# A change to a kernel

A Trainium2 kernel in raw Bass. Each change is traced through the code before it is run; then its result is given, and at the end why.

## The inputs

From the reference program:

~~~python
kernel_name = 'mk_flamingo_gated_d1_seqx_r4_d8d570'
~~~

The reference program's inputs, by name, type and shape:

~~~text
x: float32 [32, 256, 256]
ctx_1024: float32 [32, 77, 256]
mask_BxS2_if0: int32 [32, 77]
g_xattn: float32 [1]
g_ffn: float32 [1]
L0_xattn_W: float32 [256, 256]
L0_xattn_b: float32 [256]
L0_ffn_w_in: float32 [1024, 256]
L0_ffn_w_out: float32 [256, 512]
L0_ffn_w1: float32 [1024, 256]
L0_ffn_w2: float32 [8, 256, 512]
L0_ffn_wg: float32 [2, 256]
L0_ffn_we: float32 [8, 256]
L0_ffn_gb: float32 [2]
L0_ffn_eb: float32 [8]
~~~

## The kernel

This version passes the check below. Parts that the changes do not touch are left out, as marked.

~~~python
from contextlib import ExitStack
import concourse.bass as bass
from concourse import mybir
F = mybir.dt.float32
R = mybir.dt.float32r
BF = mybir.dt.bfloat16
I32 = mybir.dt.int32
ALU = mybir.AluOpType
ACT = mybir.ActivationFunctionType
AX = mybir.AxisListType.X
P = 128
NB, S, D, K = 32, 256, 256, 77
# ... lines 13 to 16 left out
NE = 8
# ... lines 18 to 21 left out
NT = NB * S
NC = 12
NTILE = 76
NG = NTILE // 4
NPAD = 96
NCH = NB // 2
MK0 = 19
CLR = 16 * 9
DCON = {n: i + 1 for i, n in enumerate(
    "idb ks0 kb0 ones rec pre_zero pre zero_row va_zero va_one wgh0 lb0 tgh brow pbias crow kcol".split())}
# ... lines 32 to 37 stand in the diff
    return sum(j for _, j, _ in ROUTES[:r])
def phase_one():
    order = []
# ... lines 41 to 49 stand in the diff
                at["r"], at["k"] = r + 1, 0
    order += [("load_x", 0, 0), ("load_x", 1, 0), ("load_kv", 0, 0), ("own", 0, 0), ("moments", 0, 0),
              ("masks", 0, 0)]
    for i in range(NB + 3):
        slots = [[] for _ in range(12)]
        def put(b, stages):
            if 0 <= b < NB:
# ... lines 57 to 71 left out
        if i % 2 == 0 and i + 2 < NB:
            slots[8].append(("load_kv", i // 2 + 1, 0))
        for slot in range(12):
            for name, b, k in slots[slot]:
                order.append((name, b, k))
                if name == "logitsT":
# ... lines 78 to 92 stand in the diff
            order.append(("weights", 0, 0))
# ... lines 94 to 126 stand in the diff
            "dcon klo mom0 mom1 xTl pad mx mhi mlo rden att aTl x1 n2 x2l LG u f res sl rv rdif rsub rcc roh rslot rrec "
# ... lines 128 to 134 stand in the diff
        y2 = y.rearrange("n (k d) -> (n k) d", k=2)
        tab = nc.dram_tensor("tab_dram", (NC * NT + NPAD * P, 4), F, kind="Internal").ap()
        ps = ctx.enter_context(nc.psum_tensor("ps", [P, 8, 512], F))
        bank_of, user, turn = {}, [None] * 8, {"P": 0, "S": 0, "F": 0, "B": 0}
        def freed(use):
            kind, n, k = use
            return {
                "xT": lambda: (s["xTl"], n + 1), "mm": lambda: (s["mx"], 4 * n + k + 1), "mT": lambda: (s["mT"], n + 1),
                "sc": lambda: (s["P"], 4 * n + k + 1), "val": lambda: (s["OT"], 2 * n + k + 1),
                "O": lambda: (s["att"], n + 1), "aT": lambda: (s["aTl"], n + 1), "pj": lambda: (s["x1"], n + 1),
                "x2T": lambda: (s["x2l"], n + 1), "lg": lambda: (s["lgT"], n + 1), "lgt": lambda: (s["LG"], n + 1),
                "ha": lambda: (s["u"], 4 * n + k + 1), "hb": lambda: (s["f"], 4 * n + k + 1),
                "so": lambda: (s["res"], 2 * n + k + 1), "rank": lambda: (s["roh"], n + 1),
                "T1": lambda: (s["nt"], 3), "T2": lambda: (s["en"], 1), "T3": lambda: (s["ei"], 2),
                "z": lambda: (s["z2l"], 2 * n + k + 1), "ha2": lambda: (s["u2"], 4 * n + k + 1),
                "hb2": lambda: (s["f2"], 4 * n + k + 1), "ex": lambda: (s["acc1"], 2 * n + k + 1),
            }[kind]()
        def take(ring, *use):
            first, count, wide = {"P": (0, 2, 2), "S": (4, 2, 1), "F": (6, 2, 1), "B": (0, 8, 1)}[ring]
            i = first + wide * (turn[ring] % count)
            turn[ring] += 1
            bank_of[use] = ps[:, i:i + 2, :] if wide == 2 else ps[:, i, :]
            before = user[i]
            user[i:i + wide] = [use] * wide
            return bank_of[use], freed(before) if before else (s["dcon"], DCON["idb"])
        def sbs(c):
# ... lines 161 to 169 stand in the diff
        gx = sb("gx", [P, 2])
        tg = sb("tg", [P, 3])
        used = {}
        def carve(rows, shape, of=w2a):
# ... lines 174 to 184 left out
        sb = sbs(ph1)
# ... lines 186 to 200 left out
        first = sb("first", [P, 2, K], BF)
# ... lines 202 to 228 left out
        res = sb("res", [P, 2, 2, D])
        x1 = sb("x1", [P, 5, 2, D])
# ... lines 231 to 267 left out
        slot = sb("slot", [P, 8], I32)
        stage = Pt[:, :, :].rearrange("p h s -> p (h s)")
# ... lines 270 to 273 left out
        win_s = stage[:, 0:2048].rearrange("p (c n) -> p c n", c=2)
        wout_s = stage[:, 2048:3072].rearrange("p (c n) -> p c n", c=4)
        wt_s = stage[:, 3072:3584].rearrange("p (c n) -> p c n", c=2)
        att_f = att[:, :, :, :].rearrange("p t h d -> p t (h d)")
        w2v = w2a[:, :].rearrange("p (e f h d) -> p e f h d", e=NE, f=4, h=2)
        rt = stage[:, 3680:3680 + 4 * NTILE].rearrange("p (k c) -> p k c", c=4)
# ... lines 280 to 286 stand in the diff
        sb = sbs(ph2)
        w1h = sb("w1h", [P, 2, 1024], R)
        w1l = sb("w1l", [P, 2, 1024], R)
        yt = [sb(f"yt{k}", [P, 4, 512]) for k in range(3)]
        ot = sb("ot", [P, 8, D])
        gl2 = sb("gl2", [P, 2, 4, 512], R)
        z2h = sb("z2h", [P, 2, 2, 512], R)
        z2l = sb("z2l", [P, 2, 2, 512], R)
        tt2 = sb("tt2", [P, 512])
        uu2 = sb("uu2", [P, 512])
        gf2 = sb("gf2", [P, 2, 512])
# ... lines 298 to 317 stand in the diff
            e.dma_start(gx[:, 0:1], A["g_xattn"].partition_broadcast(P)).then_inc(s["cst"], 16)
            e.dma_start(gx[:, 1:2], A["g_ffn"].partition_broadcast(P)).then_inc(s["cst"], 16)
            e.dma_start(wgf[:, :, 0:2], A["wgT"].rearrange("(c p) n -> p c n", p=P)).then_inc(s["cst"], 16)
            e.dma_start(wgf[:, :, 2:10], A["weT"].rearrange("(c p) n -> p c n", p=P)).then_inc(s["cst"], 16)
            e.dma_start(io[:, :], A["io12"].partition_broadcast(P)).then_inc(s["cst"], 16)
            for n in range(2):
                e.dma_start(mk_s[n], A["mask_BxS2_if0"][MK0 * n:(MK0, NB)[n], :].partition_broadcast(P)).then_inc(
                    s["mk"], 16)
# ... lines 326 to 343 stand in the diff
                    at = e.value_load(ti[0:1, k:k + 1], min_val=0, max_val=(NC * NT) // P + NTILE - 1)
                    e.dma_start(rt[:, k, :], tab.rearrange("(k p) c -> k p c", p=P)[bass.ds(at, 1), :, :].rearrange(
                        "o p c -> (o p) c")).then_inc(chunks(c)[0], 16)
            for stage_, b, k in order:
                h = b % 2
                if stage_ == "load_x":
                    if b >= 2:
                        e.wait_ge(s["xn"], b - 1)
                    e.dma_start(xt[:, h, :, :], A["x"][b].rearrange("(t p) d -> p t d", p=P)).then_inc(
                        s[f"xi{h}"], 16)
                elif stage_ == "own":
                    e.dma_start(own, A["own"]).then_inc(s["own"], 16)
                elif stage_ == "load_kv":
                    if b >= 1:
                        e.wait_ge(s["klo"], b)
                    e.dma_start(kf[:, :, :], A["ctxT"][b].rearrange("p (a k) -> p a k", k=K)).then_inc(
# ... lines 360 to 364 left out
                elif stage_ == "kv":
# ... lines 366 to 375 left out
                    for r, t in enumerate((khi, klo, khi)):
                        for j in range(2):
                            o = 32 * r + 16 * j
                            dst = Kst[o:o + 16, h, j, :, :, :].rearrange("p q a k -> p (q a k)")
                            e.dma_start(dst.bitcast(F), t[64 * j:64 * j + 64, :, :].bitcast(F)).then_inc(s[f"kd{h}"], 16)
                elif stage_ == "queries":
# ... lines 382 to 384 left out
                    for r, t in enumerate((xTh, xTh, xTl)):
                        dst = Xs[32 * r:32 * r + 32, h, :, :, :].rearrange("p q c t -> p (q c t)")
                        e.dma_start(dst.bitcast(F), t[:, h, :, :].bitcast(F)).then_inc(s[f"xs{h}"], 16)
                elif stage_ == "maxT":
                    e.wait_ge(s["mT"], b + 1)
                    e.dma_start(Xs[96:KR, h, :, :, :].rearrange("p q c t -> p (q c t)").bitcast(F), mT[:, h, :].bitcast(F)).then_inc(s[f"mt{h}"], 16)
                elif stage_ == "load_x1":
                    if b == 0:
                        e.wait_ge(s["ks1"], 2)
                    if b >= 5:
                        e.wait_ge(s["res"], b - 4)
                    e.dma_start(x1[:, b % 5, :, :], A["x"][b].rearrange("(t p) d -> p t d", p=P)).then_inc(s[f"xr{b % 5}"], 16)
                elif stage_ == "norm2":
# ... lines 398 to 404 stand in the diff
                    e.dma_start(y[n * S:(n + 1) * S, D:2 * D].rearrange("(t p) d -> p t d", p=P), res[:, hb, :, :]).then_inc(
                        s[f"yr{hb}"], 16)
                elif stage_ == "weights":
                    e.wait_ge(s["dcon"], DCON["lb0"])
                    e.dma_start(lbias[0:2, :], A["L0_ffn_gb"].rearrange("(n a) -> n a", a=1)).then_inc(s["lb"], 16)
                    e.dma_start(lbias[2:10, :], A["L0_ffn_eb"].rearrange("(n a) -> n a", a=1)).then_inc(s["lb"], 16)
                    e.wait_ge(s["dcon"], DCON["zero_row"])
                    e.dma_start(y[NT:NT + 1, :], res[0:1, 0, :, :].rearrange("p t d -> p (t d)")).then_inc(s["clr"], 16)
                    for n in range(NB - 4, NB):
                        e.dma_start(y[n * S:(n + 1) * S, D:2 * D].rearrange("(t p) d -> p t d", p=P), res[:, 0, :, :]).then_inc(
                            s["clr"], 16)
                elif stage_ == "clear":
# ... lines 417 to 441 stand in the diff
                e.wait_ge(s[f"o{o}"], 16 * len(range(o, NTILE, 8)))
        def tensor(e):
            for stage_, b, k in order:
                h = b % 2
                g, ks = b % G, (b // G) % 2
                if stage_ == "xT":
                    bk, (sem, v) = take("S", "xT", b, 0)
                    if b == 0:
                        e.wait_ge(s["gcon"], GCON["ident"])
                    e.wait_ge(sem, v)
# ... lines 452 to 462 left out
                    bk, (sem, v) = take("P", "mm", b, k)
# ... lines 464 to 475 left out
                    bk, (sem, v) = take("S", "mT", b, 0)
# ... lines 477 to 490 left out
                    pair, (sem, v) = take("P", "sc", b, k)
# ... lines 492 to 502 left out
                    bk, (sem, v) = take("S", "val", b, k)
# ... lines 504 to 515 left out
                    bk, (sem, v) = take("P", "O", b, 0)
# ... lines 517 to 522 left out
                    bk, (sem, v) = take("S", "aT", b, 0)
# ... lines 524 to 531 left out
                    bk, (sem, v) = take("S", "pj", b, 0)
# ... lines 533 to 545 left out
                    bk, (sem, v) = take("S", "x2T", b, 0)
# ... lines 547 to 555 left out
                    bk, (sem, v) = take("S", "lg", c, 0)
# ... lines 557 to 568 left out
                    bk, (sem, v) = take("S", "lgt", c, 0)
# ... lines 570 to 576 left out
                elif stage_ == "ffn" and k < 16:
                    fc, part = k // 4, k % 4
                    half = part // 2
# ... lines 580 to 591 left out
                    if cc == 1:
                        m.then_inc(s[("ha", "hb")[half]], 1)
                elif stage_ == "ffn":
                    hb, fc = (k - 16) // 4, k % 4
                    if fc == 0:
                        bk, (sem, v) = take(ffn_ring, "so", b, hb)
                        if b == 0:
                            e.wait_ge(s["sl"], 4)
                        e.wait_ge(sem, v)
                    if hb == 0:
                        e.wait_ge(s["gl"], 4 * b + fc + 1)
                    o = bank_of["so", b, hb][:, :].rearrange("p (t n) -> p t n", t=2)
                    for t in range(2):
                        at = hb * S + t * P
                        for n, (x, w) in enumerate(((gh, woh), (gh, wol), (gl, woh))):
                            m = e.matmul(o[:, t, :], x[:, fc, at:at + P], w[:, fc, :], start=fc == 0 and t == 0 and n == 0,
# ... lines 608 to 614 stand in the diff
                        e.wait_ge(s["gcon"], GCON["upb"])
                        e.wait_ge(s["dcon"], DCON["crow"])
                    e.wait_ge(sem, v)
                    e.wait_ge(s["rcc"], b + 1)
# ... lines 619 to 624 left out
                             carry[:, b % 2, :].unsqueeze(1).broadcast_to([P, J, NC]), start=False, stop=False,
                             skip_group_check=True)
                    e.matmul(bk[:, 0:J * NC], onesb[0:1, :], crow[:, 0:J * NC], start=False, stop=True,
                             skip_group_check=True).then_inc(s["rank"], 1)
                elif stage_ == "phase_two":
                    ffn_ring = "B"
                elif stage_ == "tiles":
                    bk, (sem, v) = take("B", ("T1", "T2", "T3")[k], 0, 0)
                    e.wait_ge(sem, v)
                    if k == 0:
                        e.wait_ge(s["rcc"], len(ROUTES))
                        e.matmul(bk[0:NC, 0:P], carry[:, len(ROUTES) % 2, :], onesb[:, :], start=True, stop=True).then_inc(s["T1"], 1)
                    elif k == 1:
                        e.wait_ge(s["nt"], 3)
                        e.matmul(bk[:, 0:NC], ntb[:, :], upb[0:NC, 1:NC + 1], start=True, stop=True).then_inc(s["T2"], 1)
                    else:
# ... lines 641 to 643 left out
                        m.then_inc(s["T3"], 1)
                if stage_ == "load_x" and b == 0:
                    ffn_ring = "F"
# ... lines 647 to 654 stand in the diff
                for t in range(2):
                    for cc in range(2):
                        m = e.transpose(o[:, cc, t * P:(t + 1) * P], yt[c % 3][:, 2 * t2 + t, cc * P:(cc + 1) * P], ident[:, :])
                m.then_inc(s["z"], 1)
            def hidden(c, fc):
                if fc == 0:
                    e.wait_ge(s["z2l"], 2 * c + 2)
                if c == 0:
                    e.wait_ge(s["wl"], fc + 1)
                for name, off in (("ha2", fc * P), ("hb2", 512 + fc * P)):
                    bk, (sem, v) = take("B", name, c, fc)
                    e.wait_ge(sem, v)
                    n = 0
                    for cc in range(2):
                        for w, x in ((w1h, z2h), (w1h, z2l), (w1l, z2h)):
                            m = e.matmul(bk[:, :], w[:, cc, off:off + P], x[:, c % 2, cc, :], start=n == 0, stop=n == 5)
                            n += 1
                    m.then_inc(s[name], 1)
            def experts(c, t):
# ... lines 674 to 680 stand in the diff
                    e.wait_ge(sem, v)
                    o = bk[:, :].rearrange("p (h d) -> p h d", h=2)
                    for fc in range(4):
# ... lines 684 to 688 left out
                        m = e.matmul(o[:, 0, :], gl2[:, c % 2, fc, t * P:(t + 1) * P],
                                     w2v[:, bass.ds(val, 1), fc, 0, :].rearrange("p o d -> p (o d)"),
                                     start=False, stop=fc == 3, skip_group_check=True)
                    m.then_inc(s["ex"], 1)
            trans(0, 0)
            trans(0, 1)
            for c in range(-1, NG):
# ... lines 696 to 714 stand in the diff
                    e.wait_ge(s[f"kf{h}"], 16 * (b // 2 + 1))
                    if b >= 1:
                        e.wait_ge(s[f"kb{1 - h}"], 64 * ((b - 1) // 2 + 1))
                        e.wait_ge(s[f"kd{1 - h}"], 96 * ((b - 1) // 2 + 1))
                    e.activation(khi[:, :, :], kf[:, :, :], ACT.Copy).then_inc(s["khi"], 1)
# ... lines 720 to 756 left out
                elif stage_ == "attT":
# ... lines 758 to 760 left out
                    e.activation(aTh[:, :, :], bank_of["aT", b, 0][:, :].rearrange("p (c t) -> p c t", c=2),
                                 ACT.Copy).then_inc(s["aTh"], 1)
                elif stage_ == "x2T":
# ... lines 764 to 768 left out
                    e.activation(x2h[:, c % 2, :, o:o + S], bank_of["x2T", b, 0][:, :].rearrange("p (c t) -> p c t", c=2),
                                 ACT.Copy).then_inc(s["x2h"], 1)
                elif stage_ == "logits":
                    c = b // 2
                    e.wait_ge(s["lg"], c + 1)
                    if c >= 1:
                        e.wait_ge(s["lgt"], c)
# ... lines 776 to 782 stand in the diff
                        e.wait_ge(s["ha"], n + 1)
                        if n >= 2:
                            e.wait_ge(s["f"], n - 1)
                        e.activation(tt[:, n % 2, :], bank_of["ha", b, fc][:, :], ACT.Tanh, scale=0.5).then_inc(s["t"], 1)
                    if 1 <= fc < 5 and part == 1:
# ... lines 788 to 791 left out
                        e.activation(gh[:, fc - 1, :], gf[:, n % 2, :], ACT.Copy).then_inc(s["gh"], 1)
                elif stage_ == "route" and k == R_EXP1:
                    J = ROUTES[b][1]
                    e.wait_ge(s["rdif"], b + 1)
                    e.activation(ng[:, 0:J], ng[:, 0:J], ACT.Exp).then_inc(s["re1"], 1)
                elif stage_ == "route" and k == R_EXP2:
                    J = ROUTES[b][1]
# ... lines 799 to 817 left out
            def trans(c, t2):
                e.wait_ge(s["z"], 2 * c + t2 + 1)
                if c >= 2 and t2 == 0:
                    e.wait_ge(s["hb2"], 4 * (c - 1))
                e.activation(z2h[:, c % 2, :, t2 * S:(t2 + 1) * S], bank_of["z", c, t2][:, :].rearrange(
                    "p (c t) -> p c t", c=2), ACT.Copy).then_inc(s["z2h"], 1)
            def hidden(c, fc):
                n = 4 * c + fc
                e.wait_ge(s["ha2"], n + 1)
                if n:
                    e.wait_ge(s["u2"], n)
                e.activation(tt2[:, :], bank_of["ha2", c, fc][:, :], ACT.Tanh, scale=0.5).then_inc(s["t2"], 1)
                e.wait_ge(s["f2"], n + 1)
                if c >= 2:
                    e.wait_ge(s["ex"], 8 * (c - 1))
                e.activation(gh2[:, c % 2, fc, :], gf2[:, fc % 2, :], ACT.Copy).then_inc(s["gh2"], 1)
            trans(0, 0)
            trans(0, 1)
            for c in range(-1, NG):
                for k in range(4):
# ... lines 838 to 847 stand in the diff
                    i = e.bn_stats(st[:, n, t, :], src[:, t, :])
                i.then_inc(s[f"mom{n}"], 1)
# ... lines 850 to 855 left out
            def route(r):
# ... lines 857 to 941 left out
                step(e.tensor_tensor(OHR[:, 0:J, :], bank_of["rank", r, 0][:, 0:J * NC].rearrange("p (j c) -> p j c", c=NC), oh,
                                     ALU.mult), "roh", r + 1)
# ... lines 944 to 968 left out
                step(e.tensor_reduce(rec[:, 0:J, 1:3], lh, AX, ALU.add), "rrec", r + 1)
                yield
# ... lines 971 to 979 stand in the diff
            e.tensor_copy(identb[:, :], ident[:, :]).then_inc(s["dcon"], 1)
            e.memset(Kst[0:96, :, :, :, :, :].bitcast(F), 0.0).then_inc(s["dcon"], 1)
            e.memset(Kbd[:, :, :, :, :, :].bitcast(F), 0.0).then_inc(s["dcon"], 1)
# ... lines 983 to 988 left out
            e.memset(pre.rearrange("p (n c) -> p n c", c=4)[:, :, 0:1].bitcast(I32), NT).then_inc(s["dcon"], 1)
            e.memset(res[:, 0, :, :], 0.0).then_inc(s["dcon"], 1)
# ... lines 991 to 993 left out
            e.memset(wgh[:, :, :].bitcast(F), 0.0).then_inc(s["dcon"], 1)
# ... lines 995 to 1005 left out
            for stage_, b, k in order:
# ... lines 1007 to 1070 left out
                elif stage_ == "x2T":
                    c, o = b // 2, (b % 2) * S
                    e.wait_ge(s["x2h"], b + 1)
                    low(x2l[:, c % 2, :, o:o + S], ("x2T", b, 0), x2h[:, c % 2, :, o:o + S]).then_inc(s["x2l"], 1)
                elif stage_ == "logitsT":
                    c = b // 2
                    e.wait_ge(s["lgt"], c + 1)
# ... lines 1078 to 1084 stand in the diff
                        e.wait_ge(s["t"], n + 1)
                        e.scalar_tensor_tensor(tt[:, n % 2, :], tt[:, n % 2, :], 1.0, bank_of["ha", b, fc][:, :], ALU.add,
                                               ALU.mult).then_inc(s["u"], 1)
                    elif part == 3:
                        n = 4 * b + fc
                        e.wait_ge(s["u"], n + 1)
                        e.wait_ge(s["hb"], n + 1)
# ... lines 1092 to 1098 stand in the diff
                    e.wait_ge(s["x1"], n + 1)
                    if n == 0:
                        e.wait_ge(s["clr"], CLR)
                    if b >= 1:
                        e.wait_ge(s[f"yr{hb}"], 16 * b)
                    e.scalar_tensor_tensor(res[:, hb, :, :], bank_of["so", b, hb][:, :].rearrange("p (t n) -> p t n", t=2),
                                           tg[:, 2:3], x1[:, n % 5, :, :], ALU.mult, ALU.add).then_inc(s["res"], 1)
# ... lines 1106 to 1109 left out
                elif stage_ == "weights":
                    for n, (lo, src, hi) in enumerate(((wgh[:, :, 10:20], wgf[:, :, :], wgh[:, :, 0:10]),
# ... lines 1112 to 1114 left out
                        e.tensor_tensor(lo, src, hi.bitcast(F), ALU.subtract).then_inc(s["sl"], 1)
                elif stage_ == "split":
                    split(b)
                elif stage_ == "tiles":
                    tiles(e, k)
            def trans(c, t2):
                e.wait_ge(s["z2h"], 2 * c + t2 + 1)
                if c >= 2 and t2 == 0:
                    e.wait_ge(s["hb2"], 4 * (c - 1))
                at = slice(t2 * S, (t2 + 1) * S)
                low(z2l[:, c % 2, :, at], ("z", c, t2), z2h[:, c % 2, :, at]).then_inc(s["z2l"], 1)
            def hidden(c, fc):
                n = 4 * c + fc
                e.wait_ge(s["t2"], n + 1)
                if n:
                    e.wait_ge(s["f2"], n)
                e.scalar_tensor_tensor(uu2[:, :], tt2[:, :], 1.0, bank_of["ha2", c, fc][:, :], ALU.add, ALU.mult).then_inc(s["u2"], 1)
                e.wait_ge(s["u2"], n + 1)
                e.wait_ge(s["hb2"], n + 1)
                if n >= 2:
                    e.wait_ge(s["gl2"], n - 1)
                e.tensor_tensor(gf2[:, fc % 2, :], uu2[:, :], bank_of["hb2", c, fc][:, :], ALU.mult).then_inc(s["f2"], 1)
            def experts(c, t):
# ... lines 1138 to 1144 left out
                if t % 2 == 0:
                    e.wait_ge(s[f"ly{c % 3}{t // 2}"], 32 * (c // 3 + 1))
                for n in range(2):
                    v = bank_of["ex", k, n][:, :].rearrange("p (h d) -> p h d", h=2)
                    e.wait_ge(s["ex"], 2 * k + n + 1)
                    if n:
                        e.wait_ge(s["acc1"], 2 * k + 1)
                    e.scalar_tensor_tensor(ot[:, o, :], v[:, 0, :], rt[:, k, 1 + n:2 + n],
                                           ot[:, o, :] if n else yt[c % 3][:, t, D:2 * D], ALU.mult, ALU.add).then_inc(s["acc0"], 1)
                    e.wait_ge(s["acc0"], 2 * k + n + 1)
                    e.scalar_tensor_tensor(ot[:, o, :], v[:, 1, :], rt[:, k, 1 + n:2 + n], ot[:, o, :],
                                           ALU.mult, ALU.add).then_inc(s["acc1"], 1)
            trans(0, 0)
            trans(0, 1)
            for c in range(-1, NG):
                for k in range(4):
# ... lines 1161 to 1170 stand in the diff
            if k == 0:
                e.wait_ge(s["T1"], 1)
                e.tensor_scalar(nti[:, 0, :], bank_of["T1", 0, 0][0:NC, 0:P], float(P - 1), None, ALU.add).then_inc(s["nt"], 1)
# ... lines 1174 to 1177 left out
            elif k == 1:
                en = bank_of["T2", 0, 0][:, 0:NC]
                e.wait_ge(s["T2"], 1)
# ... lines 1181 to 1185 left out
                e.tensor_reduce(tk[:, 4:5], past[:, :], AX, ALU.add).then_inc(s["tk"], 1)
                e.wait_ge(s["tk"], 3)
                e.scalar_tensor_tensor(tk[:, 5:6], tk[:, 4:5], float(NT // P), kcol[:, :], ALU.mult, ALU.add).then_inc(s["tk"], 1)
                e.wait_ge(s["tk"], 4)
                e.tensor_tensor(tk[:, 0:1], tk[:, 5:6], tk[:, 3:4], ALU.subtract).then_inc(s["tk"], 1)
# ... lines 1191 to 1193 left out
                e.tensor_reduce(tk[:, 1:3], pen[:, :, :], AX, ALU.add).then_inc(s["tk"], 1)
            else:
                o = bank_of["T3", 0, 0]
                e.wait_ge(s["T3"], 1)
                e.wait_ge(s["pj"], NB)
                e.tensor_copy(ti[:, :], o[0:1, 0:NTILE]).then_inc(s["ti"], 1)
                e.tensor_copy(ei[:, :, 0], o[0:1, P:P + NTILE]).then_inc(s["ei"], 1)
                e.tensor_scalar(ei[:, :, 1], o[0:1, 2 * P:2 * P + NTILE], 1.0, None, ALU.add).then_inc(s["ei"], 1)
        def gpsimd(e):
            def gather(c, t):
# ... lines 1204 to 1220 stand in the diff
                    e.wait_ge(s[("xn", "n2")[n]], b)
                e.tensor_scalar(ve[:, n, :], mv[:, n, :, 1], EPS, None, ALU.add).then_inc(s[f"ve{n}"], 1)
# ... lines 1223 to 1245 left out
            for stage_, b, k in order:
# ... lines 1247 to 1262 left out
                elif stage_ == "xT":
# ... lines 1264 to 1268 left out
                    e.tensor_tensor(first[:, h, :], pad[:, b, :], caus[:, :], ALU.add).then_inc(s["first"], 1)
                elif stage_ == "proj":
                    root(1, b)
                elif stage_ == "bias":
                    if b == 0:
                        e.wait_ge(s["dcon"], DCON["brow"])
# ... lines 1275 to 1281 stand in the diff
                        e.wait_ge(s["gh"], n + 1)
                        e.tensor_tensor(gl[:, fc - 1, :], gf[:, n % 2, :], gh[:, fc - 1, :].bitcast(F), ALU.subtract).then_inc(s["gl"], 1)
                elif stage_ == "route":
                    t0, J, _ = ROUTES[b]
                    j = k - R_SCAT
                    if j == 0:
                        if b == 0:
                            e.wait_ge(s["dcon"], DCON["rec"])
                        else:
                            e.wait_ge(s["scat"], 16 * scatters_before(b))
# ... lines 1292 to 1298 left out
                        if b == 0:
                            e.wait_ge(s["clr"], CLR)
                    if j >= 0:
# ... lines 1302 to 1317 stand in the diff
                if c >= 2 and fc == 0:
# ... lines 1319 to 1347 stand in the diff
        block.scalar(scalar)
        block.vector(vector)
# ... lines 1350 to 1386 left out
~~~

## The check

Each version is built for the chip and then run in the instruction-level simulator with its race detector on. The run must end, and the outputs must be finite and agree with the reference within bounds. A version can fail by a data race, a semaphore race, a deadlock, NaN or inf, wrong values, a read of memory that it has not written, or a refusal by the build. The simulator fills memory that was never written with NaN and refuses most reads of bytes that still belong to an earlier tile.

## Change 1, to the kernel above

~~~diff
--- before.py
+++ after.py
@@ -32,6 +32,7 @@
 GCON = {n: i + 7 for i, n in enumerate("ident caus cauT upb kint fold foldb".split())}
 ROUTES = [(4 * c - 4, 8, c) for c in range(1, NCH - 2, 2)] + [(4 * c, 4, c) for c in (NCH - 2, NCH - 1)]
 R_EXP1, R_EXP2, R_RANK, R_SCAT = 3, 6, 20, 30
+FFN_LEFT = 24 * (NCH - 2) + 16
 def route_pieces(r):
     return R_SCAT + ROUTES[r][1]
 def scatters_before(r):
@@ -41,9 +42,15 @@
     at = {"ffn": 0, "r": 0, "k": 0}
     held = len(ROUTES) - 2
     logits = set()
+    def ffn(lo, hi):
+        order.extend(("ffn", n // 24, n % 24) for n in range(lo, hi))
+    def drain(lo, hi):
+        order.extend(("drain", n // 24, n % 24) for n in range(lo, hi))
     def route():
         r = at["r"]
         if r < len(ROUTES) and ROUTES[r][2] in logits and not (r == held and at["k"] >= R_SCAT):
+            if at["k"] == R_RANK:
+                order.append(("rank", r, 0))
             order.append(("route", r, at["k"]))
             at["k"] += 1
             if at["k"] == route_pieces(r):
@@ -78,15 +85,15 @@
                     logits.add(b // 2)
             if slot == 3 and i + 2 < NB:
                 order.append(("load_x", i + 2, 0))
-            while at["ffn"] < (12 * (i - 5) + slot - 9) // 2 * 2:
-                order.append(("ffn", at["ffn"] // 24, at["ffn"] % 24))
+            while at["ffn"] < ((12 * (i - 5) + slot - 9) // 2 * 2 if i < NB + 2 else FFN_LEFT - (14, 12, 10, 8, 6, 4, 4, 2, 0)[min(slot, 8)]):
+                ffn(at["ffn"], at["ffn"] + 1)
+                drain(at["ffn"], at["ffn"] + 1)
                 at["ffn"] += 1
                 for _ in range(1 if i < NB - 1 else 3):
                     route()
             if i == NB + 2 and slot == 4:
                 held = None
-            if i == NB + 2 and 5 <= slot < 9:
-                order.append(("split", slot - 5, 0))
+                order.append(("load_w", 1, 0))
         if i == NB + 1:
             order.append(("load_w", 0, 0))
         if i == 0:
@@ -94,33 +101,44 @@
         if 1 <= i < 5:
             order.append(("clear", i - 1, 0))
     order.append(("phase_two", 0, 0))
-    n, w, g, k = 0, 4, 0, 0
-    while at["ffn"] < 24 * NCH:
-        for _ in range(3):
-            route()
-        order.append(("ffn", at["ffn"] // 24, at["ffn"] % 24))
-        at["ffn"] += 1
-        n += 1
-        if at["r"] == len(ROUTES) - 1 and at["k"] > R_RANK + 3 or at["r"] == len(ROUTES):
-            if n % 2 == 0 and k < 3:
-                order.append(("tiles", 0, k))
-                k += 1
-            elif k == 3 and w < 14:
-                order.append(("split", w, 0))
-                w += 1
-            elif k == 3 and g < 4:
-                order.append(("gather", 0, g))
-                g += 1
-    while at["r"] < len(ROUTES):
-        route()
-    order += [("tiles", 0, x) for x in range(k, 3)]
-    order += [("gather", x // 4, x % 4) for x in range(g, 8)]
-    order.append(("records", 0, 0))
-    return order, list(range(w, 2 * NE + 4))
+    assert at["ffn"] == FFN_LEFT and (at["r"], at["k"]) == (len(ROUTES) - 1, 0)
+    a, c = 24 * (NCH - 2), 24 * (NCH - 1)
+    last = len(ROUTES) - 1
+    drain(a + 16, a + 18)
+    order.extend(("route", last, k) for k in range(R_RANK))
+    ffn(c, c + 6)
+    order.append(("rank", last, 0))
+    order.extend(("route", last, k) for k in range(R_RANK, route_pieces(last)))
+    order.append(("tiles", 0, 0))
+    drain(c, c + 2)
+    ffn(c + 6, c + 10)
+    order.append(("tiles", 0, 1))
+    drain(c + 2, c + 4)
+    ffn(c + 10, c + 12)
+    ffn(a + 16, a + 18)
+    order.append(("tiles", 0, 2))
+    ffn(a + 18, a + 24)
+    drain(a + 18, a + 24)
+    order.append(("records", 1, 0))
+    order.extend(("split", x, 0) for x in range(4))
+    drain(c + 4, c + 8)
+    order.extend(("split", x, 0) for x in range(4, 6))
+    ffn(c + 12, c + 16)
+    drain(c + 8, c + 12)
+    order.append(("split", 6, 0))
+    drain(c + 12, c + 16)
+    order.append(("split", 7, 0))
+    ffn(c + 16, c + 24)
+    drain(c + 16, c + 18)
+    order.extend(("gather", 0, t) for t in range(4))
+    order.append(("records", 2, 0))
+    drain(c + 18, c + 24)
+    order.extend(("records", g, 0) for g in range(3, NG))
+    return order
 def build(nc, A, out):
     ctx = ExitStack()
     with ctx:
-        order, left = phase_one()
+        order = phase_one()
         names = (
             "xT mm mTp sc val O aT pj x2T lg lgt ha hb so rank T1 T2 T3 z ha2 hb2 ex "
             "tg khi xn xTh mT P ks1 OT aTh x2h lgT t gh re1 re2 sh wh z2h t2 gh2 "
@@ -128,7 +146,7 @@
             "nt en tk ti ei wl z2l u2 f2 acc0 acc1 "
             "gcon vau first xb ve0 ve1 rs0 rs1 mr nm gl tok ix gl2 "
             "cst lb w0 w1 w2 own mk kf0 kf1 vf0 vf1 kd0 kd1 kb0 kb1 xi0 xi1 xr0 xr1 xr2 xr3 xr4 xs0 xs1 "
-            "zz00 zz01 zz10 zz11 mt0 mt1 yn0 yn1 yr0 yr1 clr scat rc0 rc1 rc2 rc3 rc4 wb0 wb1 wb2 wb3 wb4 wb5 "
+            "zz00 zz01 mt0 mt1 yn0 yn1 yr0 yr1 clr scat rc0 rc1 rc2 rc3 rc4 rc5 rc6 w1l wb0 wb1 wb2 wb3 "
             "ly00 ly01 ly10 ly11 ly20 ly21 o0 o1 o2 o3 o4 o5 o6 o7")
         s = {n: ctx.enter_context(nc.semaphore("s_" + n)) for n in names.split()}
         y = nc.dram_tensor("y_dram", (NT + 1, 2 * D), F, kind="Internal").ap()
@@ -161,9 +179,12 @@
             def sb(name, shape, dt=F):
                 return c.enter_context(nc.sbuf_tensor(name, shape, dt))
             return sb
+        ph0 = ExitStack()
+        w2f = sbs(ph0)("w2f", [P, NE * 4 * 2 * D])
+        ph0.close()
         sb = sbs(ctx)
+        w2a = sb("w2a", [P, NE * 4 * 2 * D], R)
         ident = sb("ident", [P, P])
-        w2a = sb("w2a", [P, NE * 4 * 2 * D], R)
         Pt = sb("Pt", [P, H, S])
         onesb = sb("onesb", [P, P], BF)
         carry = sb("carry", [P, 2, NC], BF)
@@ -280,7 +301,7 @@
         ints = stage[0:1, 3984:4096].bitcast(I32)
         ti = ints[:, 0:NTILE]
         ei = stage[0:1, 3072:3072 + 2 * NTILE].bitcast(I32).rearrange("p (t k) -> p t k", k=2)
-        ix = stage[:, 3232:3240].bitcast(I32)
+        ix = stage[:, 3232:3236].bitcast(I32)
         tri, thr, cwt, io12, dif = io[:, 0:16], io[:, 16:20], io[:, 20:28], io[:, 28:40], io[:, 40:64]
         ph1.close()
         ph2 = ExitStack()
@@ -298,20 +319,14 @@
         gh2 = sb("gh2", [P, 2, 4, 512], R)
         ph2.close()
         def chunks(c):
-            k = min(c, 2) + (c > 5) + (c > 11)
-            return s[f"rc{k}"], 16 * 4 * (1, 1, 4, 6, 7)[k]
-        def w1_stage(x):
-            return stage[:, 512 * x:512 * x + 512].rearrange("p (c k n) -> p c k n", c=2, k=2)
-        def w2_stage(x):
-            h = 512 * (x % 6)
-            return stage[:, h:h + 512].rearrange("p (f d) -> p f d", f=2)
+            k = min(c, 4) + (c > 7) + (c > 12)
+            return s[f"rc{k}"], 16 * 4 * (1, 1, 1, 1, 4, 5, 6)[k]
+        w2r = w2f[:, :].rearrange("p (e f h d) -> p e f h d", e=NE, f=4, h=2)
+        w1f = stage[:, 0:2048].rearrange("p (c k n) -> p c k n", c=2, k=2)
+        def transposed(c, k):
+            return () if c + 2 >= NG else ((), (), (), (0, 1))[k] if c == -1 else ((), (0,), (1,), ())[k]
         def w1_part(w, fc):
             return w[:, :, :].rearrange("p c (k n) -> p c k n", k=2)[:, :, :, fc * P:(fc + 1) * P]
-        def w2_part(x, half):
-            n = x - 4
-            return w2v[:, n // 2, 2 * (n % 2):2 * (n % 2) + 2, half, :]
-        def w_landed(x):
-            return s[f"wb{x % 6}"], 16 * (x // 6 + 1) + (16 if x % 6 < 4 else 0)
         def sync(e):
             e.dma_start(mkT[:, :], A["maskT"]).then_inc(s["cst"], 16)
             e.dma_start(brow[:, :], A["L0_xattn_b"].partition_broadcast(P)).then_inc(s["cst"], 16)
@@ -326,18 +341,8 @@
             e.dma_start(win_s, A["winT"].rearrange("(c p) n -> p c n", p=P)).then_inc(s["w0"], 16)
             e.dma_start(wout_s, A["woutT"].rearrange("(c p) n -> p c n", p=P)).then_inc(s["w1"], 16)
             e.dma_start(wt_s, A["WT"].rearrange("(c p) n -> p c n", p=P)).then_inc(s["w2"], 16)
-            def load_w(x):
-                if x >= 6:
-                    e.wait_ge(s["wh"], x - 5)
-                    e.wait_ge(s["wl"], x - 5)
-                if x >= 4:
-                    n = x - 4
-                    src = A["w2T"][n // 2].rearrange("(f p) d -> p f d", p=P)
-                    e.dma_start(w2_stage(x), src[:, 2 * (n % 2):2 * (n % 2) + 2, :]).then_inc(s[f"wb{x % 6}"], 16)
-                else:
-                    src = A["w1T"].rearrange("(c p) (k n) -> p c k n", p=P, k=2)
-                    for c in range(2):
-                        e.dma_start(w1_stage(x)[:, c], src[:, c, :, x * P:(x + 1) * P]).then_inc(s[f"wb{x % 6}"], 16)
+            def load_w2(n):
+                e.dma_start(w2r[:, n, :, 1, :], A["w2T"][n].rearrange("(f p) d -> p f d", p=P)).then_inc(s[f"wb{n // 2}"], 16)
             def records(c):
                 for t in range(4):
                     k = 4 * c + t
@@ -398,7 +403,7 @@
                     e.wait_ge(s["n2"], b + 1)
                     e.dma_start(y[b * S:(b + 1) * S, 0:D].rearrange("(t p) d -> p t d", p=P), xn2[:, :, :]).then_inc(
                         s[f"yn{h}"], 16)
-                elif stage_ == "ffn" and k in (19, 23):
+                elif stage_ == "drain" and k in (19, 23):
                     hb = (k - 16) // 4
                     n = 2 * b + hb
                     e.wait_ge(s["res"], n + 1)
@@ -417,25 +422,21 @@
                     e.wait_ge(s["dcon"], DCON["pre"])
                     e.dma_start(tab.rearrange("(p k r) c -> p k (r c)", p=P, r=24)[:, 9 * b:9 * b + 9, :],
                                 pre.unsqueeze(1).broadcast_to([P, 9, 96])).then_inc(s["clr"], 16)
+                elif stage_ == "load_w" and b == 0:
+                    e.wait_ge(s["val"], 2 * NB)
+                    e.dma_start(stage[:, 0:2048].rearrange("p (c n) -> p c n", c=2), A["w1T"].rearrange("(c p) n -> p c n", p=P)
+                                ).then_inc(s["w1l"], 16)
+                    for n in range(NE - 1):
+                        load_w2(n)
                 elif stage_ == "load_w":
-                    e.wait_ge(s["val"], 2 * NB)
-                    for x in range(6):
-                        load_w(x)
-                elif stage_ == "split":
-                    if b + 6 < 2 * NE + 4:
-                        load_w(b + 6)
+                    e.wait_ge(s["x1"], NB)
+                    load_w2(NE - 1)
                 elif stage_ == "tiles" and k == 2:
                     e.wait_ge(s["ti"], 1)
                     e.wait_ge(s["scat"], 16 * (NT // P))
                     records(0)
-                    records(1)
                 elif stage_ == "records":
-                    records(2)
-                    for x in left:
-                        if x + 6 < 2 * NE + 4:
-                            load_w(x + 6)
-                    for c in range(3, NG):
-                        records(c)
+                    records(b)
             for n in ("yn0", "yn1", "yr0", "yr1"):
                 e.wait_ge(s[n], 16 * (NB // 2))
             for o in range(8):
@@ -608,7 +609,7 @@
                                          stop=fc == 3 and n == 2, skip_group_check=True)
                     if fc == 3:
                         m.then_inc(s["so"], 1)
-                elif stage_ == "route" and k == R_RANK:
+                elif stage_ == "rank":
                     J = ROUTES[b][1]
                     bk, (sem, v) = take(ffn_ring, "rank", b, 0)
                     if b == 0:
@@ -647,8 +648,8 @@
             def trans(c, t2):
                 bk, (sem, v) = take("B", "z", c, t2)
                 e.wait_ge(sem, v)
-                if c < 2:
-                    e.wait_ge(s[f"zz{c}{t2}"], 32)
+                if c == 0:
+                    e.wait_ge(s[f"zz0{t2}"], 32)
                 else:
                     e.wait_ge(s[f"ly{c % 3}{t2}"], 32 * (c // 3 + 1))
                 o = bk[:, :].rearrange("p (c t) -> p c t", c=2)
@@ -674,7 +675,7 @@
                 k = 4 * c + t
                 if k == 0:
                     e.wait_ge(s["ei"], 2)
-                    e.wait_ge(s["wl"], 2 * NE + 4)
+                    e.wait_ge(s["wl"], 4 + NE)
                 for n in range(2):
                     val = e.value_load(ei[0:1, k, n:n + 1], min_val=0, max_val=NE - 1)
                     bk, (sem, v) = take("B", "ex", k, n)
@@ -696,19 +697,21 @@
                 for k in range(4):
                     if c + 1 < NG:
                         hidden(c + 1, k)
-                    if c + 2 < NG and k in (1, 2):
-                        trans(c + 2, k - 1)
+                    for t2 in transposed(c, k):
+                        trans(c + 2, t2)
                     if 0 <= c:
                         experts(c, k)
         def scalar(e):
             e.wait_ge(s["cst"], 16 * 7)
             e.activation(tg[:, 0:2], gx[:, :], ACT.Tanh).then_inc(s["tg"], 1)
             def split(x):
-                e.wait_ge(*w_landed(x))
                 if x < 4:
-                    e.activation(w1_part(w1h, x), w1_stage(x), ACT.Copy).then_inc(s["wh"], 1)
+                    if x == 0:
+                        e.wait_ge(s["w1l"], 16)
+                    e.activation(w1_part(w1h, x), w1f[:, :, :, x * P:(x + 1) * P], ACT.Copy).then_inc(s["wh"], 1)
                 else:
-                    e.activation(w2_part(x, 0), w2_stage(x), ACT.Copy).then_inc(s["wh"], 1)
+                    e.wait_ge(s[f"wb{(x - 4) // 2}"], 32)
+                    e.activation(w2v[:, x - 4, :, 0, :], w2r[:, x - 4, :, 1, :], ACT.Copy).then_inc(s["wh"], 1)
             for stage_, b, k in order:
                 h = b % 2
                 if stage_ == "kv":
@@ -776,7 +779,7 @@
                     if c == 0:
                         e.wait_ge(s["lb"], 32)
                     e.activation(lgT[:, :], bank_of["lg", c, 0][0:20, :], ACT.Identity, bias=lbias[:, 0:1]).then_inc(s["lgT"], 1)
-                elif stage_ == "ffn":
+                elif stage_ == "drain":
                     fc, part = k // 4, k % 4
                     if fc < 4 and part == 1:
                         n = 4 * b + fc
@@ -838,10 +841,9 @@
                     if c + 1 < NG:
                         hidden(c + 1, k)
                     if c == -1:
-                        for x in left[3 * k:3 * k + 3] if k < 3 else left[9:]:
-                            split(x)
-                    if c + 2 < NG and k in (1, 2):
-                        trans(c + 2, k - 1)
+                        split(8 + k)
+                    for t2 in transposed(c, k):
+                        trans(c + 2, t2)
         def vector(e):
             def moments(src, n, b):
                 for t in range(2):
@@ -971,9 +973,10 @@
             def split(x):
                 e.wait_ge(s["wh"], x + 1)
                 if x < 4:
-                    i = e.tensor_tensor(w1_part(w1l, x), w1_stage(x), w1_part(w1h, x).bitcast(F), ALU.subtract)
+                    i = e.tensor_tensor(w1_part(w1l, x), w1f[:, :, :, x * P:(x + 1) * P], w1_part(w1h, x).bitcast(F), ALU.subtract)
                 else:
-                    i = e.tensor_tensor(w2_part(x, 1), w2_stage(x), w2_part(x, 0).bitcast(F), ALU.subtract)
+                    i = e.tensor_tensor(w2v[:, x - 4, :, 1, :], w2r[:, x - 4, :, 1, :], w2v[:, x - 4, :, 0, :].bitcast(F),
+                                        ALU.subtract)
                 i.then_inc(s["wl"], 1)
             nonlocal_count = [0]
             e.wait_ge(s["gcon"], GCON["ident"])
@@ -1078,7 +1081,7 @@
                     o = bank_of["lgt", c, 0][:, 0:64].rearrange("p (t n) -> p t n", t=4)
                     e.tensor_copy(LGg[:, 4 * (c % 4):4 * (c % 4) + 4, :], o[:, :, 0:2])
                     e.tensor_copy(LGe[:, 4 * (c % 4):4 * (c % 4) + 4, :], o[:, :, 2:10]).then_inc(s["LG"], 1)
-                elif stage_ == "ffn" and k < 16:
+                elif stage_ == "drain" and k < 16:
                     fc, part = k // 4, k % 4
                     if part == 1:
                         n = 4 * b + fc
@@ -1092,7 +1095,7 @@
                         if n >= 2:
                             e.wait_ge(s["gl"], n - 1)
                         e.tensor_tensor(gf[:, n % 2, :], tt[:, n % 2, :], bank_of["hb", b, fc][:, :], ALU.mult).then_inc(s["f"], 1)
-                elif stage_ == "ffn" and k in (19, 23):
+                elif stage_ == "drain" and k in (19, 23):
                     hb = (k - 16) // 4
                     n = 2 * b + hb
                     e.wait_ge(s["so"], n + 1)
@@ -1161,10 +1164,9 @@
                     if c + 1 < NG:
                         hidden(c + 1, k)
                     if c == -1:
-                        for x in left[3 * k:3 * k + 3] if k < 3 else left[9:]:
-                            split(x)
-                    if c + 2 < NG and k in (1, 2):
-                        trans(c + 2, k - 1)
+                        split(8 + k)
+                    for t2 in transposed(c, k):
+                        trans(c + 2, t2)
                     if 0 <= c:
                         experts(c, k)
         def tiles(e, k):
@@ -1204,17 +1206,15 @@
                 e.indirect_dma_start(yt[c % 3][:, t, :], None, y,
                                      bass.IndirectOffsetOnAxis(ap=rt[:, 4 * c + t, 0:1].bitcast(I32), axis=0),
                                      bounds_check=NT, oob_is_err=True).then_inc(s[f"ly{c % 3}{t // 2}"], 16)
-            def gather_z(c, t):
-                e.indirect_dma_start(yt[c][:, t, 0:D], None, y2,
-                                     bass.IndirectOffsetOnAxis(ap=rt[:, 4 * c + t, 3:4].bitcast(I32), axis=0),
-                                     bounds_check=2 * NT + 1, oob_is_err=True).then_inc(s[f"zz{c}{t // 2}"], 16)
-            def gather_res(c, t):
-                k = 4 * c + t
-                if k == 0:
-                    e.wait_ge(s["yr0"], 16 * NCH)
-                    e.wait_ge(s["yr1"], 16 * NCH)
-                e.indirect_dma_start(yt[c][:, t, D:2 * D], None, y2, bass.IndirectOffsetOnAxis(ap=ix[:, k:k + 1], axis=0),
-                                     bounds_check=2 * NT + 1, oob_is_err=True).then_inc(s[f"ly{c}{t // 2}"], 16)
+            def gather_z(t):
+                e.indirect_dma_start(yt[0][:, t, 0:D], None, y2,
+                                     bass.IndirectOffsetOnAxis(ap=rt[:, t, 3:4].bitcast(I32), axis=0),
+                                     bounds_check=2 * NT + 1, oob_is_err=True).then_inc(s[f"zz0{t // 2}"], 16)
+            def gather_res(t):
+                if t == 0:
+                    e.wait_ge(s["ix"], 1)
+                e.indirect_dma_start(yt[0][:, t, D:2 * D], None, y2, bass.IndirectOffsetOnAxis(ap=ix[:, t:t + 1], axis=0),
+                                     bounds_check=2 * NT + 1, oob_is_err=True).then_inc(s[f"ly0{t // 2}"], 16)
             def root(n, b):
                 e.wait_ge(s[f"mom{n}"], 2 * b + 2)
                 if b >= 1:
@@ -1275,7 +1275,7 @@
                     e.wait_ge(s[f"xr{b % 5}"], 16 * (b // 5 + 1))
                     e.tensor_tensor(x1[:, b % 5, :, :], x1[:, b % 5, :, :], brow[:, :].unsqueeze(1).broadcast_to([P, 2, D]),
                                     ALU.add).then_inc(s["xb"], 1)
-                elif stage_ == "ffn":
+                elif stage_ == "drain":
                     fc, part = k // 4, k % 4
                     if 1 <= fc < 5 and part == 1:
                         n = 4 * b + fc - 1
@@ -1302,16 +1302,14 @@
                         e.indirect_dma_start(tab, bass.IndirectOffsetOnAxis(ap=slot[:, j:j + 1], axis=0), rec[:, j, :], None,
                                              bounds_check=NC * NT - 1, oob_is_err=False).then_inc(s["scat"], 16)
                 elif stage_ == "gather":
-                    if b + k == 0:
+                    if k == 0:
                         e.wait_ge(s["pj"], NB)
                         e.wait_ge(s["yn0"], 16 * NCH)
                         e.wait_ge(s["yn1"], 16 * NCH)
-                    if k == 0:
-                        e.wait_ge(*chunks(b))
-                    gather_z(b, k)
+                        e.wait_ge(*chunks(0))
+                    gather_z(k)
                     if k == 3:
-                        e.tensor_scalar(ix[:, 4 * b:4 * b + 4], rt[:, 4 * b:4 * b + 4, 3].bitcast(I32), 1, None,
-                                        ALU.add).then_inc(s["ix"], 1)
+                        e.tensor_scalar(ix[:, :], rt[:, 0:4, 3].bitcast(I32), 1, None, ALU.add).then_inc(s["ix"], 1)
             def hidden(c, fc):
                 n = 4 * c + fc
                 e.wait_ge(s["gh2"], n + 1)
@@ -1319,29 +1317,52 @@
                     e.wait_ge(s["ex"], 8 * (c - 1))
                 e.tensor_tensor(gl2[:, c % 2, fc, :], gf2[:, fc % 2, :], gh2[:, c % 2, fc, :].bitcast(F),
                                 ALU.subtract).then_inc(s["gl2"], 1)
-            for c in range(-1, NG):
+            def scatter(c, t):
+                k = 4 * c + t
+                e.wait_ge(s["acc1"], 2 * k + 2)
+                e.indirect_dma_start(out.rearrange("b s d -> (b s) d"),
+                                     bass.IndirectOffsetOnAxis(ap=rt[:, k, 0:1].bitcast(I32), axis=0), ot[:, k % 8, :],
+                                     None, bounds_check=NT - 1, oob_is_err=False).then_inc(s[f"o{k % 8}"], 16)
+            e.wait_ge(s["yr0"], 16 * NCH)
+            e.wait_ge(s["yr1"], 16 * NCH)
+            e.wait_ge(*chunks(1))
+            gather(1, 0)
+            gather(1, 1)
+            hidden(0, 0)
+            gather(1, 2)
+            hidden(0, 1)
+            gather(1, 3)
+            hidden(0, 2)
+            gather_res(0)
+            gather_res(1)
+            hidden(0, 3)
+            gather_res(2)
+            gather_res(3)
+            e.wait_ge(*chunks(2))
+            hidden(1, 0)
+            gather(2, 0)
+            gather(2, 1)
+            hidden(1, 1)
+            scatter(0, 0)
+            gather(2, 2)
+            gather(2, 3)
+            hidden(1, 2)
+            scatter(0, 1)
+            hidden(1, 3)
+            scatter(0, 2)
+            scatter(0, 3)
+            e.wait_ge(*chunks(3))
+            for t in range(4):
+                gather(3, t)
+            for c in range(1, NG):
                 for t in range(4):
                     if c + 1 < NG:
                         hidden(c + 1, t)
-                    if c < 1:
+                    scatter(c, t)
+                    if c + 3 < NG:
                         if t == 0:
-                            e.wait_ge(s["ix"], c + 2)
-                        gather_res(c + 1, t)
-                    if c == -1:
-                        if t == 0:
-                            e.wait_ge(s["res"], NB)
-                            e.wait_ge(*chunks(2))
-                        gather(2, t)
-                    if 0 <= c:
-                        k = 4 * c + t
-                        e.wait_ge(s["acc1"], 2 * k + 2)
-                        e.indirect_dma_start(out.rearrange("b s d -> (b s) d"),
-                                             bass.IndirectOffsetOnAxis(ap=rt[:, k, 0:1].bitcast(I32), axis=0), ot[:, k % 8, :],
-                                             None, bounds_check=NT - 1, oob_is_err=False).then_inc(s[f"o{k % 8}"], 16)
-                        if c + 3 < NG:
-                            if t == 0:
-                                e.wait_ge(*chunks(c + 3))
-                            gather(c + 3, t)
+                            e.wait_ge(*chunks(c + 3))
+                        gather(c + 3, t)
         block = ctx.enter_context(nc.Block())
         block.tensor(tensor)
         block.sync(sync)
~~~

### Trace

1. Hunks in diff order.
   - `FFN_LEFT` = 24·14+16 = 352.
   - `phase_one`: `ffn`/`drain` helpers, a separate `rank` entry, a new tail order, `load_w` 0 and 1, and no `left` list.
   - Semaphores: `zz10 zz11 wb4 wb5` go; `rc5 rc6 w1l` come.
   - SBUF: `w2f` is allocated in `ph0` and closed, and `w2a` is then the first tensor of `ctx`.
   - `ix` shrinks to 4 columns. `chunks` has 7 groups. `w2r`, `w1f` and `transposed` are new.
   - Sync: `load_w2`, whole w1 on `w1l`, `records(b)`.
   - Tensor: `rank` stage, `zz0`, `wl` threshold 4+NE, `transposed`.
   - Scalar and Vector: `split` rewritten, `ffn` work renamed `drain`.
   - GpSimd: `gather_z`/`gather_res` for group 0, an explicit prologue, `scatter`.

2. Main-loop counts. At i = 33, slot 11, the bound is (12·28+2)//2·2 = 338. At i = 34, slot 0 gives 352−14 = 338, slot 4 gives 346, slots 5 and 6 give 348, slot 7 gives 350, slot 8 gives 352. The first half of the assert holds. `ROUTES` has 7+2 = 9 entries and `held` = 7. The second half needs logits 15 to be noted late in i = 34; its slot lies in the left-out lines 57 to 71, so no fault is claimed.

3. Chunk counts. c = 0..3 map to rc0..rc3 with 1 group each, c = 4..7 to rc4 (4), 8..12 to rc5 (5), 13..18 to rc6 (6). The sum is 19 = NG, and each threshold is 64 times its groups. Records 0, 1, 2 and 3..18 are issued once each. This closes.

4. Splits and weights. Order entries give splits 0..7 and the c = −1 loop gives `split(8 + k)` for 8..11, a total of 12. The PE waits `wl` ≥ 4+8 = 12. Two experts share each `wb`, 16 each, and the wait is 32; expert 7 is loaded by `load_w` 1. Counts match. `w2f` and `w2a` are both 16384·4 = 64 KiB, and `w2a` takes the place freed by `w2f`. Is a carved phase-one buffer still live under `w2r[:, n, :, 1, :]` after `val` ≥ 64? The carve offsets are left out, so this stays undecided.

5. The tail order on the engines. The PE skips `drain` and `route`; Vector acts on `drain`, `route`, `tiles` and `split`. With c = 360, block 15:
   - `ffn(c, c+6)`, rank, route 20..., tiles 0;
   - `drain(c, c+2)`, `ffn(c+6, c+10)`, tiles 1;
   - `drain(c+2, c+4)`, `ffn(c+10, c+12)`, `ffn(a+16, a+18)`, tiles 2;
   - then `ffn(a+18, a+24)`, `drain(a+18, a+24)`, splits 0..3, `drain(c+4, c+8)`.

6. gh/gl reuse. Does block 15 overwrite `gh` before block 14's output matmuls read it? The PE's k = 19 of block 14 needs `gl` ≥ 60, produced by `drain` k = 17, which is in `drain(a+16, a+18)`. The first `gh` copy for block 15 is k = 5, in `drain(c+4, c+8)`, behind those matmuls in the order. The exact guard is in left-out lines 788 to 791. No cycle comes from this pair.

7. PSUM ring after `phase_two`. `ffn_ring = "B"`: 8 banks, width 1, `turn["B"]` = 0. A hidden matmul group covers two parts (`half = part // 2`, increment at `cc == 1`), so one bank per half. The take itself is in left-out lines 580 to 591; first assume it uses `ffn_ring`, like `so` and `rank`. Takes in PE order:
   - ha(15,0) bank 0, hb(15,0) bank 1, ha(15,1) bank 2;
   - rank(8) bank 3, T1 bank 4;
   - hb(15,1) bank 5, ha(15,2) bank 6, T2 bank 7;
   - hb(15,2) bank 0, prior ha(15,0), waits `u` ≥ 61;
   - so(14,0) bank 1, prior hb(15,0), waits `f` ≥ 61;
   - T3 bank 2, prior ha(15,1), `"ha": (s["u"], 4 * n + k + 1)` = 4·15+1+1 = 62.

8. Can the early waits be met? Vector runs `drain(c, c+2)` after tiles 0; k = 1 gives `u` = 61. `drain(c+2, c+4)`, k = 3, gives `f` = 61 and comes before tiles 2. So hb(15,2) and so(14,0) get their banks. For its bank T2 waits only for what held bank 7 in phase one. Those close.

9. Can T3's wait be met? The `u` increment is in Vector's `drain` branch, `part == 1`, once per (block, fc). Blocks 0..14 give 60 and k = 1 of block 15 gives 61. The 62nd is k = 5 = c+5, inside `drain(c+4, c+8)`, which stands after `("tiles", 0, 2)` and after splits 0..3. Vector's own tiles 2 begins `e.wait_ge(s["T3"], 1)`. `T3` is incremented by the PE only after `take("B", ...)` and `e.wait_ge(sem, v)`, that is `u` ≥ 62. The PE waits for Vector's later `u`; Vector waits for the PE's T3. The Trainium skill ("Trainium Architecture — The Big Picture") gives each engine its own instruction stream and counter, joined only by semaphores, so neither can step over its wait. No other line increments `u`.

10. Does the finding rest on the left-out take? If ha/hb used the two-bank "F" ring instead, ha(15,1) in `ffn(c, c+6)` would reuse ha(15,0)'s bank and wait `u` ≥ 61 before the PE reaches `rank`. Vector's `u` 61 comes after the route pieces that read `bank_of["rank", r, 0]`. That is also a cycle. Both readings hang.

11. Semaphore wait on GpSimd: `gather_res(0)` waits `ix` ≥ 1, produced by its own earlier `gather` entry, k == 3. `transposed(-1, 3)` gives (0, 1) and c ≥ 0 gives one half at k = 0 and at k = 1, so each group up to 18 is transposed once (0 by the prologue). These close.

12. Weighing. The undecided carve overlap and the logits slot rest on unseen lines. The wait of T3 on `u` ≥ 62 against Vector's wait on T3 with `u` stuck at 61 is present on every schedule. The forecast is a deadlock near `("tiles", 0, 2)`.

Verdict before the run: it deadlocks (chance of passing: 5 in 100).

### Result

The version deadlocked.

~~~text
DeadlockException: Deadlock detected!
simulate(): machine quiescent with 12 timeline(s) still parked — deadlock:
  Core 0: PE waits for DVE, DVE waits for PE.
  Core 0: PE is stuck at I-5903 (EventSemaphore, just before kernel.py:644): s_u (Sem158) is 61 and must be >= 62. DVE I-20507 (TensorScalarPtr, kernel.py:1089) would add 1, but comes 12 instructions after I-20486, where DVE is stuck; 2 more instructions would add to it.
  Core 0: DVE is stuck at I-20486 (EventSemaphore, just before kernel.py:1201): s_T3 (Sem117) is 0 and must be >= 1. PE I-5906 (Matmult, kernel.py:644) would add 1, but comes 3 instructions after I-5903, where PE is stuck.
  Core 0: ACT is stuck at I-17282 (Activation, kernel.py:795): s_so (Sem113) is 28 and must be >= 30. PE I-5920 (Matmult, kernel.py:608) would add 1, but comes 15 instructions after I-5903, where PE is stuck; 3 more instructio
~~~

## Trying a fix

Step 9 found this fault: PE at I-5903 wants `s_u` 62 for T3's bank, DVE at I-20486 wants `s_T3` 1, and I-20507 would supply the 62. ACT's `s_so` wait at 28 follows; its text is cut. The repair must put k = 5 before tiles 2.

~~~diff
--- before.py
+++ after.py
@@ -114,5 +114,5 @@
     ffn(c + 6, c + 10)
     order.append(("tiles", 0, 1))
-    drain(c + 2, c + 4)
+    drain(c + 2, c + 6)
     ffn(c + 10, c + 12)
     ffn(a + 16, a + 18)
@@ -122,5 +122,5 @@
     order.append(("records", 1, 0))
     order.extend(("split", x, 0) for x in range(4))
-    drain(c + 4, c + 8)
+    drain(c + 6, c + 8)
     order.extend(("split", x, 0) for x in range(4, 6))
     ffn(c + 12, c + 16)
~~~

Vector now raises `u` to 62 before its wait on `T3`. It needs only `t` 62, from the tanh that stands before ACT's `gh` copy. That copy now blocks ACT and GpSimd earlier, until `so` is 30, but PE needs neither of them to get there: bank 3 is free at `roh` 9 and `gl` is 60. Entry counts stay equal. Later ring takes close on paper; the unseen carve offsets and phase two could still hide a race. Chance of passing: 77 in 100.

The patched version passed the check.

The run confirms the cause: with entries 4 and 5 drained before `("tiles", 0, 2)`, the check passes. The patch cures the fault (not run on a chip). It gives up ACT's splits 0 to 3 running ahead of its wait for `so` 30. The try's "must put k = 5 before tiles 2" is too strict. By the bank list of step 7, `("tiles", 0, 2)` placed before `ffn(c + 10, c + 12)` would give T3 bank 0, whose release is `u` 61, already issued by then; so(14,0) would then take bank 2 and wait for `u` 62, so k = 5 would still have to stand before `drain(a + 18, a + 24)`, but not before tiles 2 (not run).

## Why change 1 failed

The deciding rule comes from the code: `take` walks one ring in PE order, and the release that each take inherits from `freed` must be issued by its other engine before that engine waits, directly or through another engine, on the new use or on anything that PE issues after that take. Before the change one `ffn` entry stood for PE's matmuls and for Vector's work on them, so PE's part could not be placed ahead of Vector's in the list. The Trainium skill's big-picture page joins independent instruction streams only by semaphores, so a chip would hang too (not run).

The trace in hindsight. The trace's forecast was right. Step 9 decided it, on the bank list of step 7.

Step 11 is false where it says "c ≥ 0 gives one half at k = 0 and at k = 1": `((), (0,), (1,), ())[k]` gives half 0 at k = 1 and half 1 at k = 2. Its total, each group once, stands.

Step 7 assumed that the left-out take uses `ffn_ring`; the run fits that reading, and step 10's other ring did not occur. Step 6 left the `gh` guard open; ACT's wait for `so` 30 likely is that guard. The doubts of steps 2 and 4 rested on unseen lines: the build passed the assert, and the patched version keeps the weight staging and passes.

To carry over. When a schedule is reordered so that one engine runs ahead through a shared PSUM ring, list the takes in that engine's order. Check that each inherited release is issued by its other engine before that engine waits, directly or through another engine, on the new use or on anything behind that take.
